# A change to a kernel

A Trainium2 kernel in raw Bass. Each change is traced through the code before it is run; then its result is given, and at the end why.

## The inputs

From the reference program:

~~~python
kernel_name = 'mk_seq_postln_d2_jaxref_r8_462d90'
~~~

The reference program's inputs, by name, type and shape:

~~~text
L0_attn_x: float32 [4, 1024, 128]
L0_attn_gamma: float32 [128]
L0_attn_w_q: float32 [128, 1024]
L0_attn_w_kv: float32 [128, 2048]
L0_attn_null_kv: float32 [16, 4, 64]
L0_attn_q_scale: float32 [64]
L0_attn_k_scale: float32 [64]
L0_attn_w_out: float32 [1024, 128]
L0_ffn_router_w: float32 [8, 128]
L0_ffn_gate_w: float32 [8, 352, 128]
L0_ffn_up_w: float32 [8, 352, 128]
L0_ffn_down_w: float32 [8, 128, 352]
L1_attn_q_weight: float32 [128, 16, 8]
L1_attn_v_weight: float32 [128, 16, 8]
L1_attn_out_w: float32 [128, 128]
L1_attn_out_b: float32 [128]
L1_ffn_gate_w: float32 [128, 16]
L1_ffn_gate_b: float32 [16]
L1_ffn_shared_wg: float32 [128, 64]
L1_ffn_shared_wu: float32 [128, 64]
L1_ffn_shared_wd: float32 [64, 128]
L1_ffn_experts_wg: float32 [16, 128, 64]
L1_ffn_experts_wu: float32 [16, 128, 64]
L1_ffn_experts_wd: float32 [16, 64, 128]
~~~

## The kernel

This version passes the check below. Parts that the changes do not touch are left out, as marked.

~~~python
from contextlib import ExitStack
import numpy as np
import concourse.bass as bass
from concourse import mybir
F32 = mybir.dt.float32
BF16 = mybir.dt.bfloat16
I32 = mybir.dt.int32
U32 = mybir.dt.uint32
ALU = mybir.AluOpType
ACT = mybir.ActivationFunctionType
AX = mybir.AxisListType
P = 128
NB, SEQ, D = 4, 1024, 128
TT = SEQ // P
H, DH = 16, 64
NNULL = 2
HG = 4
NG = H // HG
TURNS = NB * NG
KW = HG * DH
NKEY = SEQ + NNULL
# ... lines 22 to 29 left out
EPS = 1e-5
CREDIT = 1
# ... lines 32 to 34 left out
CH = NB * P
# ... lines 36 to 42 left out
TAB = HG * NKT + TT * HG
# ... lines 44 to 46 left out
def constants():
    sl = slopes()
    p = np.arange(P)[:, None, None]
    jt = np.arange(TT)
# ... lines 51 to 63 left out
    selr = np.zeros((4, 2, 3, 4, 2, DH), np.float32)
# ... lines 65 to 74 left out
    blk = np.zeros((P, P), np.float32)
    for h in range(H1):
        blk[h * DH1:(h + 1) * DH1, h * DH1:(h + 1) * DH1] = DH1 ** -0.5
    rank = np.concatenate([np.tile(E0 - np.arange(E0), NB), np.tile(E1 - np.arange(E1), NB)])
# ... lines 79 to 87 left out
def build(nc, a, out):
    ctx = ExitStack()
    with ctx:
        def sb(name, shape, dt=F32, scope=ctx):
            return scope.enter_context(nc.sbuf_tensor(name, shape, dt))
        def ps(name, shape, dt=F32, scope=ctx):
            return scope.enter_context(nc.psum_tensor(name, shape, dt))
        X = sb("X", [P, TT, NB, D])
        idf = sb("idf", [P, P])
        idb = sb("idb", [P, P], BF16)
        rank = sb("rank", [P, NB * (E0 + E1)])
        half = sb("half", [P, 2, 64])
        rw0 = sb("rw0", [P, E0])
        w1q = sb("w1q", [P, 2, D])
        ow1 = sb("ow1", [P, D])
        xn = sb("xn", [P, NB, D])
        zero = sb("zero", [P, D])
        st_zy = ctx.enter_context(nc.semaphore("st_zy"))
        st_z, zero_ok = ctx.enter_context(nc.semaphore("st_z")), ctx.enter_context(nc.semaphore("zero_ok"))
# ... lines 107 to 143 stand in the diff
        yg = nc.dram_tensor("yg", (E0 * FULL + GAP, D), F32).ap()
        spent = []
        with ExitStack() as sc:
            def s1(name):
                spent.append(nc.alloc_semaphore(name))
                return spent[-1]
            wt = sb("wts", [P, 2, 3 * KW], F32, sc)
            wo = sb("wo", [P, 2, 2, D], F32, sc)
            tabs = sb("tabs", [P, NG, TAB], F32, sc)
            GK = sb("GK", [P, NKEY], BF16, sc)
            E = sb("E", [P, TT, 2, 2, DH], BF16, sc)
            selr = sb("selr", [6 * HG, 4, P], BF16, sc)
            nvt = sb("nvt", [NNULL, NG, KW], F32, sc)
            nkT = sb("nkT", [P, 2 * NG, NNULL], F32, sc)
            scl = sb("scl", [P, 3], F32, sc)
            sums = sb("sums", [P, 2, 32], F32, sc)
# ... lines 160 to 162 left out
            w1qt = sb("w1qt", [P, D], F32, sc)
            w1v = sb("w1v", [P, D], F32, sc)
            w1m = sb("w1m", [P, D], F32, sc)
            blk = sb("blk", [P, D], F32, sc)
            nks = sb("nks", [H * NNULL, 2, DH], F32, sc)
            nk2 = sb("nk2", [H * NNULL, 2, DH], F32, sc)
            nkss = sb("nkss", [H * NNULL, 2], F32, sc)
            gam = sb("gam", [P, 1], F32, sc)
            xnt = nc.dram_tensor("xnt", (P, NB, TT, P), F32).ap()
            xnst = sb("xnst", [P, 2, NB, P], F32, sc)
            xT = sb("xT", [P, 2, NKEY], F32, sc)
# ... lines 174 to 182 left out
            RT = sb("RT", [6 * HG, SEQ], BF16, sc)
            GQ = sb("GQ", [P, 2, 2, SEQ], BF16, sc)
            QT = sb("QT", [P, 2, 2, SEQ], F32, sc)
            KT = sb("KT", [P, 2, 2, NKEY], F32, sc)
            V = sb("V", [P, 2, NKT, KW], F32, sc)
            Psum = sb("Psum", [P, 2, 2, SEQ], F32, sc)
            Pr = [sb(f"P{i}", [P, 2, NQ[i + 1]], F32, sc) for i in range(4)]
            OT = sb("OT", [P, 2, SEQ], F32, sc)
            rden = sb("rden", [P, 2, 4, 4], F32, sc)
            part = sb("part", [P, 2, 2, 4, D], F32, sc)
# ... lines 193 to 204 stand in the diff
            sq_ok, bd_ok, rn_ok, r_ok, e_ok = s1("sq_ok"), s1("bd_ok"), s1("rn_ok"), s1("r_ok"), s1("e_ok")
            tab_ok, nk_ok = s1("tab_ok"), s1("nk_ok")
            qk, exp_ok, cut, pv, add_ok, ot_ok = s1("qk"), s1("exp_ok"), s1("cut"), s1("pv"), s1("add_ok"), s1("ot_ok")
            summed, x_sum = s1("summed"), s1("x_sum")
# ... lines 209 to 212 left out
            AT = {"P00": "0b", "P01": "0b", "P02": "1b", "P03": "2a", "N0": "3b", "T0": "4b", "V3": "4b", "P10": "5a", "P11": "5b",
# ... lines 214 to 216 left out
            BANK = dict(zip(AT, (0, 1, 1, 0, 0, 0, 1, 1, 0, 1, 0, 1, 0, 1, 0, 1, 1, 0, 0, 1, 0, 1, 1, 0, 1, 0, 0, 1)))
            PREP = tuple(AT)
            PROJ = (("P00", "P01", "P02", "P03"), ("P10", "P11", "P12", "P13"))
            NORMS, TURNED, EDGE, ROOTS = ("N0", "N1"), ("T0", "T1"), ("E0", "E1"), ("R0", "R1")
# ... lines 221 to 225 left out
            def prepared(n, k):
                return len(PREP) * n + PREP.index(k) + 1
            def emptied(n, k):
                same = [j for j in PREP if BANK[j] == BANK[k]]
                return len(same) * n + same.index(k) + 1
            def formed(t, p, j):
# ... lines 232 to 268 stand in the diff
                def clear(t):
                    sp.dma_start(xg.rearrange("(t p r) d -> p t r d", t=TURNS, p=P)[:, bass.ds(t, 1)].rearrange("p t r d -> p (t r) d"),
# ... lines 271 to 294 stand in the diff
                    bank = BANK[k]
                    t = n - 1
                    if not alone and k in PAIR_BEFORE:
                        p, j = PAIR_BEFORE[k]
# ... lines 299 to 301 left out
                    before = [j for j in PREP[:PREP.index(k)] if BANK[j] == bank]
                    if before:
                        pe.wait_ge(prep_ev[bank], emptied(n, before[-1]))
                    elif not isinstance(n, int) or n:
                        pe.wait_ge(prep_ev[bank], emptied(n - 1, SPREAD[1][2 + bank]))
                def project(n, r, lap, c, j, alone):
# ... lines 308 to 316 stand in the diff
                    free_for_prep(n, k, alone)
                    pe.wait_ge(sq_ok, 8 * n + 4 * c + 4)
                    for j in range(4):
                        last = nc.tensor.matmul(W[BANK[k]][32 * j:32 * j + 32, :], sums[:, j % 2, :], sq[:, j, :], start=True, stop=True)
                    last.then_inc(prep_mm, 1)
                def norms_turned(n, c, alone):
                    k = TURNED[c]
                    free_for_prep(n, k, alone)
                    pe.wait_ge(prep_ev[BANK[NORMS[c]]], emptied(n, NORMS[c]))
                    for u in range(4):
                        last = nc.tensor.transpose(W[BANK[k]][:, u * P:(u + 1) * P], rows_n[:, u * P:(u + 1) * P], idf[:])
                    last.then_inc(prep_mm, 1)
                def vals(n, r, j, alone):
                    k = VALS[j]
                    free_for_prep(n, k, alone)
# ... lines 332 to 338 stand in the diff
                    last.then_inc(prep_mm, 1)
                def edges(n, c, alone):
                    k = EDGE[c]
                    free_for_prep(n, k, alone)
                    pe.wait_ge(e_ok, 14 * n + 7 * c + 7)
                    w = W[BANK[k]][:].bitcast(BF16).rearrange("p (a n) -> p a n", a=2)
                    for p in range(2):
                        for u in range(4):
                            last = nc.tensor.transpose(w[:, p, u * P:(u + 1) * P], E[:, 4 * c + u, p].rearrange("p a d -> p (a d)"), idb[:])
                    last.then_inc(prep_mm, 1)
                def roots(n, r, c, alone):
                    k = ROOTS[c]
                    free_for_prep(n, k, alone)
                    pe.wait_ge(r_ok, 10 * n + 5 * c + 5)
                    w = W[BANK[k]][:].bitcast(BF16)
# ... lines 354 to 360 stand in the diff
                    free_for_prep(n, k, alone)
                    if j == 0:
                        pe.wait_ge(prep_ev[BANK[ROOTS[c]]], emptied(n, ROOTS[c]))
                    nc.tensor.matmul(W[BANK[k]][:], selr[:, j, :], RT[:, 512 * c:512 * c + 512], start=True, stop=True).then_inc(prep_mm, 1)
                def prepare(n, r, lap, at, alone=False):
                    for c in range(2):
                        for j in range(4):
                            if AT[PROJ[c][j]] == at:
                                project(n, r, lap, c, j, alone)
# ... lines 370 to 384 left out
                def scores(t, r, p, jt):
# ... lines 386 to 390 left out
                    if jt == 0:
                        for k in SPREAD[1][2 * p:2 * p + 2]:
                            pe.wait_ge(prep_ev[BANK[k]], emptied(t, k))
                    lag = 2 if jt >= 6 else 1
                    for c in range(0, n, 512):
                        w = min(512, n - c)
                        for hh in range(2):
                            d = slice(hh * DH, (hh + 1) * DH)
                            if c == 0:
                                pe.wait_ge(exp_ok, 2 * STEPS * t + 2 * (STEPS + s - lag) + hh + 1)
# ... lines 401 to 409 left out
                def values(t, r, p, jt):
                    s = p * NKT + jt
                    m = min(P, NKEY - jt * P)
                    if s == 0:
                        pe.wait_ge(prep_ev[BANK["R0"]], emptied(t, "R0"))
                        pe.wait_ge(prep_ev[BANK["V2"]], emptied(t, "V2"))
                    if jt == 0:
                        pe.wait_ge(ot_ok, CREDIT + 4 * t + 2 * p)
# ... lines 418 to 427 left out
                def masses(t, p, ahead):
# ... lines 429 to 438 left out
                    last.then_inc(out_mm, 1)
                def masses_turned(t, p, ahead):
# ... lines 441 to 449 left out
                    last.then_inc(out_mm, 1)
                def outputs(t, r, lap, p, half_, ahead):
                    if half_ == 0 and p == 0:
                        pe.wait_ge(ld_wo[r], 16 * (lap + 1))
# ... lines 454 to 459 left out
                    pe.wait_ge(ot_ok, CREDIT + 4 * t + 2 * p + half_ + 1)
                    hold(pe)
                    for u in range(4):
                        at = half_ * 512 + u * P
                        for hh in range(2):
                            d = slice(hh * DH, (hh + 1) * DH)
                            last = nc.tensor.matmul(W[hh][:, u * P:(u + 1) * P], OT[d, p, at:at + P], wo[d, r, p, :], start=True, stop=True)
                            if u == 3:
                                last.then_inc(out_mm, 1)
                def turn(t, r, lap, ahead):
                    past = not isinstance(t, int) or t
                    for s in range(STEPS):
# ... lines 472 to 486 left out
                        elif past:
# ... lines 488 to 492 left out
                        if ahead:
                            prepare(t + 1, 1 - r, lap + r, f"{s}b")
                def finish(t, r):
                    values(t, r, 1, NKT - 1)
                    masses(t, 1, False)
# ... lines 498 to 526 stand in the diff
                    turn(2 * i + 2, 0, i + 1, True)
                turn(TURNS - 1, 1, TURNS // 2 - 1, False)
# ... lines 529 to 535 stand in the diff
                    act.wait_ge(prep_mm, prepared(n, k))
                    if not isinstance(n, int) or n:
                        act.wait_ge(prep_ev[BANK[SPREAD[c][j]]], emptied(n - 1, SPREAD[c][j]))
                    hold(act)
                    nc.scalar.copy(raw[:, c, j, :], W[BANK[k]][:]).then_inc(prep_ev[BANK[k]], 1)
                def square(n, c, j):
                    k = PROJ[c][j]
                    act.wait_ge(prep_ev[BANK[k]], emptied(n, k))
                    if c == 1:
                        act.wait_ge(prep_mm, prepared(n, NORMS[0]))
                    elif not isinstance(n, int) or n:
                        act.wait_ge(prep_mm, prepared(n - 1, NORMS[1]))
                    hold(act)
                    nc.scalar.activation(sq[:, j, :], raw[:, c, j, :], ACT.Square).then_inc(sq_ok, 1)
                def edges_out(n, r, c):
                    k = EDGE[c]
                    act.wait_ge(prep_mm, prepared(n, k))
                    nc.scalar.copy(GQ[:, r, :, 512 * c:512 * c + 512],
                                   W[BANK[k]][:].bitcast(BF16).rearrange("p (a n) -> p a n", a=2)).then_inc(prep_ev[BANK[k]], 1)
# ... lines 555 to 562 left out
                def weights(t, r, p, jt):
# ... lines 564 to 568 left out
                    if jt == 0:
                        act.wait_ge(out_mm, formed(t - 1, p, 0))
# ... lines 571 to 576 left out
                    for hh in range(2):
                        act.wait_ge(qk, 2 * STEPS * t + 2 * s + hh + 1)
                        hold(act)
                        nc.scalar.activation(probs(p, jt)[0:m, hh, 0:n], S[hh][0:m, at:at + n], ACT.Exp,
                                             bias=keyb[0:m, r, (2 * p + hh) * NKT + jt:(2 * p + hh) * NKT + jt + 1]).then_inc(exp_ok, 1)
                def pair_out(t, p):
                    act.wait_ge(pv, STEPS * t + STEPS + (p + 1) * NKT)
                    act.wait_ge(out_mm, formed(t - 1, p, 5))
                    for k in range(2):
                        hold(act)
                        nc.scalar.copy(OT[:, p, k * 512:(k + 1) * 512], O[:, k * 512:(k + 1) * 512]).then_inc(ot_ok, 1)
                def turn(t, r, ahead):
                    for s in range(STEPS):
                        weights(t, r, s // NKT, s % NKT)
                        if s == 0 and (not isinstance(t, int) or t):
                            pair_out(t - 1, 1)
                        if ahead:
# ... lines 594 to 613 stand in the diff
                    turn(2 * i + 2, 0, True)
                turn(TURNS - 1, 1, False)
                pair_out(TURNS - 1, 1)
            @block.vector
            def _(dve):
                credit(dve, *out_ev)
                dve.sem_inc(add_ok, PAST_ADD)
                dve.sem_inc(x_sum, PAST_SUM)
                def rows_out(n, c):
                    k = NORMS[c]
                    dve.wait_ge(prep_mm, prepared(n, k))
                    nc.vector.tensor_copy(rows_n[:], W[BANK[k]][:]).then_inc(prep_ev[BANK[k]], 1)
                def norms_out(n, c):
                    k = TURNED[c]
                    dve.wait_ge(prep_mm, prepared(n, k))
# ... lines 629 to 633 left out
                    nc.vector.tensor_scalar(nm[:, c, :, 0:2 * HG].rearrange("p u (j h) -> p u j h", j=4), w[:, :, :, 0:2], 1e-24, None,
                                            ALU.max).then_inc(prep_ev[BANK[k]], 1)
                def vals_out(n, r, j):
                    k = VALS[j]
                    dve.wait_ge(prep_mm, prepared(n, k))
                    nc.vector.tensor_copy(V[:, r, 2 * j:2 * j + 2, :].rearrange("p a n -> p (a n)"), W[BANK[k]][:]).then_inc(prep_ev[BANK[k]], 1)
                def parts(n, c):
                    dve.wait_ge(rn_ok, 8 * n + 4 * c + 4)
                    if not isinstance(n, int) or n:
                        dve.wait_ge(prep_mm, prepared(n - 1, ROOTS[c]))
# ... lines 644 to 648 left out
                    nc.vector.tensor_tensor(heads(ee[:, 0]), rn[:, c, :, 0:2 * HG].rearrange("p u (j h) -> p u j h", j=4)[:, :, 0:4:2],
                                            heads(rn[:, c, :, 2 * HG:]), ALU.mult).then_inc(e_ok, 1)
# ... lines 651 to 653 left out
                    nc.vector.tensor_tensor(ee[:, 1].rearrange("p u h -> p (u h)"),
                                            tabs[:, bass.ds(n % NG, 1), ga:ga + 4 * HG].rearrange("p a n -> p (a n)"),
                                            ee[:, 0].rearrange("p u h -> p (u h)"), ALU.subtract).then_inc(e_ok, 1)
                    for k in range(2):
                        dve.wait_ge(r_ok, rk + 2 * k + 1)
                        hold(dve)
                        nc.vector.tensor_tensor(rres[:, k], own if k == 0 else rres[:, 0], R[:, at:at + 4, :, k], ALU.subtract).then_inc(r_ok, 1)
                        dve.wait_ge(e_ok, ek + 2 * k + 2)
                        hold(dve)
                        nc.vector.tensor_copy(E[:, at:at + 4, :, :, k], heads(ee[:, k + 1])).then_inc(e_ok, 1)
# ... lines 664 to 668 left out
                        nc.vector.tensor_tensor(heads(ee[:, k + 2]), heads(ee[:, k + 1]), E[:, at:at + 4, :, :, k], ALU.subtract).then_inc(e_ok, 1)
                    dve.wait_ge(e_ok, ek + 6)
                    hold(dve)
                    nc.vector.tensor_copy(E[:, at:at + 4, :, :, 2], heads(ee[:, 3])).then_inc(e_ok, 1)
                def roots_out(n, r, c):
                    k = ROOTS[c]
                    dve.wait_ge(prep_mm, prepared(n, k))
                    if c == 0:
                        nc.vector.tensor_copy(V[0:NNULL, r, NKT - 1, :], W[BANK[k]][0:NNULL, KW:2 * KW])
                    nc.vector.tensor_copy(RT[:, 512 * c:512 * c + 512], W[BANK[k]][0:6 * HG, 0:256].bitcast(BF16)).then_inc(prep_ev[BANK[k]], 1)
                def scale(n, r, c, j):
                    k = SPREAD[c][j]
                    dve.wait_ge(prep_mm, prepared(n, k))
                    dve.wait_ge(prep_ev[BANK[PROJ[c][j]]], emptied(n, PROJ[c][j]))
                    hold(dve)
                    if j % 2 == 0:
                        nc.vector.scalar_tensor_tensor(QT[:, r, j // 2, 512 * c:512 * c + 512], raw[:, c, j, :], scl[:, 2:3], W[BANK[k]][:],
                                                       ALU.mult, ALU.mult).then_inc(prep_ev[BANK[k]], 1)
# ... lines 687 to 709 left out
                def add(t, p, jt):
# ... lines 711 to 719 left out
                    nc.vector.tensor_tensor(x, x, probs(p, jt)[0:m, :, 0:NQ[jt]], ALU.add).then_inc(add_ok, 1)
                def masses_out(t, p):
                    dve.wait_ge(out_mm, formed(t, p, 0))
                    hold(dve)
                    nc.vector.tensor_copy(rows_d[:], W[0][:]).then_inc(out_ev[0], 1)
                def shares_out(t, p):
                    dve.wait_ge(out_mm, formed(t, p, 1))
                    hold(dve)
                    nc.vector.reciprocal(rden[:, p], W[1][:].rearrange("p (u j x) -> p u j x", u=4, j=4)[:, :, :, 0]).then_inc(out_ev[1], 1)
                def outputs_out(t, p, half_):
                    for hh in range(2):
                        dve.wait_ge(out_mm, formed(t, p, 2 + 2 * half_ + hh))
# ... lines 732 to 735 left out
                        nc.vector.tensor_tensor(part[:, half_, hh], W[hh][:].rearrange("p (u d) -> p u d", u=4),
                                                rden[:, p, :, 2 * half_ + hh].unsqueeze(2).broadcast_to([P, 4, D]),
                                                ALU.mult).then_inc(out_ev[hh], 1)
                def gather(t, p, half_):
# ... lines 740 to 743 left out
                    nc.vector.tensor_tensor(part[:, half_, 0], part[:, half_, 0], part[:, half_, 1], ALU.add).then_inc(summed, 1)
# ... lines 745 to 747 left out
                    nc.vector.tensor_tensor(x, x, part[:, half_, 0], ALU.add).then_inc(x_sum, 1)
                def turn(t, r, ahead):
                    past = not isinstance(t, int) or t
                    for s in range(STEPS):
# ... lines 752 to 777 left out
                        if late:
                            add(t, (s - 1) // NKT, (s - 1) % NKT)
                def finish(t):
                    add(t, 1, NKT - 1)
# ... lines 782 to 787 left out
                        gather(t, 1, half_)
                nc.vector.memset(zero[:], 0.0).then_inc(zero_ok, 1)
                nc.vector.memset(half[:, 0, :], -0.5)
# ... lines 791 to 804 stand in the diff
                dve.wait_ge(scale_ok, 1)
                nc.vector.tensor_scalar(sums[:, 0, 2:4], sums[:, 0, 0:2], scl[:, 2:3], scl[:, 2:3], ALU.mult, ALU.mult).then_inc(consts, 1)
                nc.vector.tensor_tensor(nks[:, 1, :], nks[:, 0, :], nks[:, 0, :], ALU.mult).then_inc(null_ss, 1)
                dve.wait_ge(null_ss, 1)
                nc.vector.tensor_reduce(nkss[:, 0:1], nks[:, 1, :], AX.X, ALU.add).then_inc(null_ss, 1)
                dve.wait_ge(null_ss, 2)
                nc.vector.tensor_scalar(nkss[:, 0:1], nkss[:, 0:1], 1e-24, None, ALU.max).then_inc(null_ss, 1)
# ... lines 812 to 817 stand in the diff
                nc.vector.tensor_copy(w1q[:, 1, :], S[1][:, 0:D]).then_inc(m_ok, 1)
# ... lines 819 to 824 stand in the diff
                    turn(2 * i + 2, 0, True)
                turn(TURNS - 1, 1, False)
                finish(TURNS - 1)
            @block.gpsimd
            def _(pool):
                def tables(n, r):
                    pool.wait_ge(exp_ok, 2 * STEPS * n)
                    hold(pool)
                    nc.gpsimd.tensor_copy(keyb[:, r], tabs[:, bass.ds(n % NG, 1), 0:HG * NKT].rearrange("p a n -> p (a n)")).then_inc(tab_ok, 1)
                    nc.gpsimd.tensor_copy(KT[:, r, :, 0:NNULL], nkT[:, bass.ds((n % NG) * 2, 2), :]).then_inc(nk_ok, 1)
                def root(n, c, u):
                    if u == 0:
                        pool.wait_ge(prep_ev[BANK[TURNED[c]]], emptied(n, TURNED[c]))
# ... lines 838 to 841 left out
                    nc.gpsimd.tensor_tensor(rn[:, c, u], nm[:, c, u], powers, ALU.pow).then_inc(rn_ok, 1)
# ... lines 843 to 846 left out
                def cut_future(t, p, jt):
                    s = p * NKT + jt
                    m = min(P, NKEY - jt * P)
                    w = min(P - (NNULL if jt == 0 else 0), NQ[jt])
                    pool.wait_ge(exp_ok, 2 * STEPS * t + 2 * STEPS + 2 * s + 2)
                    hold(pool)
                    own = probs(p, jt)[0:m, :, 0:w]
                    nc.gpsimd.affine_select(own, own, [[0, 2], [1, w]], ALU.is_ge, 0.0, base=NNULL if jt == 0 else 0,
                                            channel_multiplier=-1).then_inc(cut, 1)
                def turn(t, r, ahead):
                    past = not isinstance(t, int) or t
                    if ahead:
                        tables(t + 1, 1 - r)
                    for s in range(STEPS):
                        cut_future(t, s // NKT, s % NKT)
# ... lines 862 to 872 stand in the diff
                nc.gpsimd.tensor_copy(KT[:, 0, :, 0:NNULL], nkT[:, 0:2, :]).then_inc(nk_ok, 1)
                for s in range(STEPS):
                    prepare(0, s)
                turn(0, 0, True)
                for i in range(TURNS // 2 - 1):
                    turn(2 * i + 1, 1, True)
                    turn(2 * i + 2, 0, True)
                turn(TURNS - 1, 1, False)
# ... lines 881 to 896 left out
        def first_of(dve, vals, top, eq, key, mkey, hot, s, n, rk, w):
            shape = [P, NB, w]
            nc.vector.tensor_reduce(top, vals, AX.X, ALU.max).then_inc(s, 1)
# ... lines 900 to 902 left out
            nc.vector.tensor_tensor(key, eq, rk, ALU.mult).then_inc(s, 1)
            dve.wait_ge(s, 5 * n + 3)
            nc.vector.tensor_reduce(mkey, key, AX.X, ALU.max).then_inc(s, 1)
            dve.wait_ge(s, 5 * n + 4)
            nc.vector.tensor_tensor(hot, key, mkey.unsqueeze(2).broadcast_to(shape), ALU.is_equal).then_inc(s, 1)
        with ExitStack() as sc:
# ... lines 909 to 915 stand in the diff
            jays = routes[:, E0 + TT * NB:E0 + TT * NB + NBLK]
            below = routes[:, E0 + TT * NB + NBLK:].rearrange("p (e f) -> p e f", e=E0)
            tri = sb("tri", [P, 2, P], BF16, sc)
            xts = sb("xts0", [P, 2, CH], F32, sc)
# ... lines 920 to 931 left out
            which = sb("which", [P, 3, NBLK], F32, sc)
# ... lines 933 to 962 left out
            def since(engine, sem, n, scale=1):
                if not isinstance(n, int) or n > 0:
                    engine.wait_ge(sem, scale * n)
            @block.sync
            def _(sp):
                for dst, src in ((routes, "c_route"), (tri, "c_tri")):
                    sp.dma_start(dst[:], a[src].bitcast(dst.dtype)).then_inc(ld_r, 16)
# ... lines 970 to 974 left out
                for dst, src in ((gw1, "gw1"), (uw1, "uw1"), (dw1, "dw1"), (sel1, "c_sel1")):
                    sp.dma_start(dst[:], a[src].bitcast(dst.dtype)).then_inc(ld_3, 16)
                sp.wait_ge(cnt, 9)
                sp.wait_ge(put, 16 * TT * NB)
                sp.wait_ge(st_zy, 16 * TURNS)
# ... lines 980 to 999 left out
            def _(pe):
                def turned(c):
                    pe.wait_ge(norms[c % 2].done, nr(c) + 1)
                    if c >= 2:
                        pe.wait_ge(t_ok, c - 1)
                    for b in range(NB):
                        last = nc.tensor.transpose(T[c % 2][:, b * P:(b + 1) * P], X[:, c, b, :], idf[:])
                    last.then_inc(t_mm, 1)
# ... lines 1008 to 1103 left out
            def _(dve):
# ... lines 1105 to 1110 left out
                def place_of(c):
                    dve.wait_ge(rk_mm, c + 1)
                    dve.wait_ge(hold_ok, c + 1)
                    nc.vector.tensor_tensor(spot[:, 0], RK[c % 2][:, 0:NB * E0].rearrange("p (b e) -> p b e", b=NB),
                                            held[:].unsqueeze(1).broadcast_to([P, NB, E0]), ALU.add).then_inc(rk_ok, 1)
                    dve.wait_ge(rk_ok, c + 1)
                    nc.vector.tensor_tensor(spot[:, 1], spot[:, 0], hot0[:, c % 2], ALU.mult).then_inc(spot_ok, 1)
                    nc.vector.tensor_tensor(held[:], held[:], TOT[c % 2][:, 0:E0], ALU.add).then_inc(hold_ok, 1)
                    dve.wait_ge(spot_ok, c + 1)
                    with nc.allow_low_precision("row numbers"):
                        nc.vector.tensor_reduce(place[:, c, :], spot[:, 1], AX.X, ALU.add).then_inc(dst_ok, 1)
# ... lines 1122 to 1135 left out
                nc.vector.tensor_tensor(count[:], held[:], eoff, ALU.subtract).then_inc(cnt, 1)
# ... lines 1137 to 1140 left out
                nc.vector.tensor_reduce(blocks_of[:], over[:], AX.X, ALU.add).then_inc(cnt, 1)
                dve.wait_ge(cnt, 3)
                nc.vector.tensor_tensor(cums[:], blocks_of[:].unsqueeze(1).broadcast_to([P, E0, E0]), below, ALU.mult).then_inc(cnt, 1)
                dve.wait_ge(cnt, 4)
                nc.vector.tensor_reduce(cum[:], cums[:], AX.X, ALU.add).then_inc(cnt, 1)
# ... lines 1146 to 1150 left out
                nc.vector.tensor_reduce(which[:, 0, :], past[:, 0], AX.X, ALU.add).then_inc(cnt, 1)
                dve.wait_ge(cnt, 7)
                nc.vector.tensor_reduce(which[:, 1, :], past[:, 1], AX.X, ALU.add)
                nc.vector.scalar_tensor_tensor(which[:, 2, :], which[:, 0, :], float(FULL // P), jays, ALU.mult, ALU.add).then_inc(cnt, 1)
                dve.wait_ge(cnt, 8)
                nc.vector.tensor_scalar(e_of[:], which[:, 0, :], float(E0 - 1), None, ALU.min)
                nc.vector.tensor_tensor(r_of[:], which[:, 2, :], which[:, 1, :], ALU.subtract).then_inc(cnt, 1)
                for k in range(2):
                    nc.vector.memset(HP[k][KB0[-1][1]:P, (NK0 - 1) * P:NK0 * P], 0.0)
                def step(s, ph, lap):
                    if real(s + 1):
# ... lines 1162 to 1165 left out
                        nc.vector.tensor_tensor(hid[:, k, :], sg[:, k, :], U[k][:, 0:I0], ALU.mult).then_inc(hid_ok, 1)
# ... lines 1167 to 1173 left out
            def _(pool):
                def put_chunk(c):
                    pool.wait_ge(dst_ok, c + 1)
                    for b in range(NB):
                        nc.gpsimd.indirect_dma_start(xg, bass.IndirectOffsetOnAxis(place[:, c, b:b + 1], 0), X[:, c, b, :], None).then_inc(put, 16)
                pool.wait_ge(st_z, 16 * TURNS)
                for c in range(4):
                    norms[c % 2].pool(pool, nr(c))
                for c in range(TT):
                    if c + 4 < TT:
                        norms[c % 2].pool(pool, nr(c + 4))
                    put_chunk(c)
# ... lines 1186 to 1192 stand in the diff
            comb1 = sb("comb1", [3 * NE1, 2, CH], BF16, sc)
            xts = sb("xts", [P, CH], F32, sc)
            sg = sb("sg", [P, 2, CH], F32, sc)
            hid = sb("hid", [P, 2, CH], F32, sc)
            ys = sb("ys", [P, CH], F32, sc)
# ... lines 1198 to 1217 left out
            wt = sb("wt", [P, 3, NB, NE1], F32, sc)
# ... lines 1219 to 1225 left out
            W = ps("W3", [P, 2, CH], F32, sc)
# ... lines 1227 to 1247 left out
            def slots(after, second, second_end):
# ... lines 1249 to 1258 left out
            def _(sp):
                for c in range(TT):
                    sp.wait_ge(norm1.done, n4(c) + 1)
                    sp.dma_start(out[:, c], X[:, c]).then_inc(st_out, 16)
# ... lines 1263 to 1565 left out
def credit(engine, *signals):
    for signal in signals:
        engine.sem_inc(signal, CREDIT)
def hold(engine):
    engine.nop(nofuse=True)
def layout(x):
# ... lines 1572 to 1578 left out
        for k, (at, rows) in enumerate(KB0):
# ... lines 1580 to 1589 left out
    return {
        "x": f(x["L0_attn_x"].reshape(NB, TT, P, D).transpose(2, 1, 0, 3)),
        "gamma": f(x["L0_attn_gamma"].reshape(P, 1)),
        "q_scale": f(np.tile(x["L0_attn_q_scale"], 2).reshape(P, 1)), "k_scale": f(np.tile(x["L0_attn_k_scale"], 2).reshape(P, 1)),
# ... lines 1594 to 1620 left out
~~~

## The check

Each version is built for the chip and then run in the instruction-level simulator with its race detector on. The run must end, and the outputs must be finite and agree with the reference within bounds. A version can fail by a data race, a semaphore race, a deadlock, NaN or inf, wrong values, a read of memory that it has not written, or a refusal by the build. The simulator fills memory that was never written with NaN and refuses most reads of bytes that still belong to an earlier tile.

## Change 1, to the kernel above

~~~diff
--- before.py
+++ after.py
@@ -107,37 +107,41 @@
         def chunk(t, c):
             return t[:, bass.ds(c, 1), :, :].rearrange("p a b d -> p (a b) d")
         class Norm:
-            def __init__(self, name):
+            def __init__(self, name, slots=1):
                 s = lambda n: ctx.enter_context(nc.semaphore(f"{name}_{n}"))
+                self.slots = slots
                 self.stats, self.mean, self.var, self.root, self.done = (
                     s("stats"), s("mean"), s("var"), s("root"), s("done"))
-                self.stat, self.mv = sb(f"{name}_stat", [P, NB, 6]), sb(f"{name}_mv", [P, NB, 2])
-                self.vareps, self.rstd = sb(f"{name}_vareps", [P, NB]), sb(f"{name}_rstd", [P, NB])
+                self.stat, self.mv = sb(f"{name}_stat", [P, slots, NB, 6]), sb(f"{name}_mv", [P, slots, NB, 2])
+                self.vareps, self.rstd = sb(f"{name}_vareps", [P, slots, NB]), sb(f"{name}_rstd", [P, slots, NB])
+            def slot(self, n):
+                return n % self.slots if self.slots > 1 else 0
             def vector_stats(self, dve, src, n):
                 for b in range(NB):
-                    last = nc.vector.bn_stats(self.stat[:, b, :], src[:, b, :])
+                    last = nc.vector.bn_stats(self.stat[:, self.slot(n), b, :], src[:, b, :])
                 last.then_inc(self.stats, 1)
                 dve.wait_ge(self.stats, n + 1)
                 hold(dve)
                 for b in range(NB):
-                    last = nc.vector.bn_aggr(self.mv[:, b, :], self.stat[:, b, :])
+                    last = nc.vector.bn_aggr(self.mv[:, self.slot(n), b, :], self.stat[:, self.slot(n), b, :])
                 last.then_inc(self.mean, 1)
                 dve.wait_ge(self.mean, n + 1)
-                nc.vector.tensor_scalar(self.vareps[:], self.mv[:, :, 1], EPS, None, ALU.add).then_inc(self.var, 1)
+                nc.vector.tensor_scalar(self.vareps[:, self.slot(n)], self.mv[:, self.slot(n), :, 1], EPS, None, ALU.add).then_inc(self.var, 1)
             def vector_apply(self, dve, src, dst, n):
                 dve.wait_ge(self.root, n + 1)
                 for b in range(NB):
-                    last = nc.vector.tensor_scalar(dst[:, b, :], src[:, b, :], self.mv[:, b, 0:1],
-                                                   self.rstd[:, b:b + 1], ALU.subtract, ALU.mult)
+                    last = nc.vector.tensor_scalar(dst[:, b, :], src[:, b, :], self.mv[:, self.slot(n), b, 0:1],
+                                                   self.rstd[:, self.slot(n), b:b + 1], ALU.subtract, ALU.mult)
                 last.then_inc(self.done, 1)
             def vector(self, dve, src, dst, n):
                 self.vector_stats(dve, src, n)
                 self.vector_apply(dve, src, dst, n)
             def pool(self, pool, n):
                 pool.wait_ge(self.var, n + 1)
-                nc.gpsimd.tensor_tensor(self.rstd[:], self.vareps[:], half[:, 0, 0:NB], ALU.pow).then_inc(self.root, 1)
+                nc.gpsimd.tensor_tensor(self.rstd[:, self.slot(n)], self.vareps[:, self.slot(n)], half[:, 0, 0:NB], ALU.pow).then_inc(self.root, 1)
         norm = Norm("norm")
         norm1 = Norm("norm1")
+        first = Norm("first", TT)
         NBLK = 40
         FULL = NB * SEQ
         xg = nc.dram_tensor("xg", (E0 * FULL + GAP, D), F32).ap()
@@ -193,12 +197,12 @@
             S = [ps(f"S{i}", [P, SEQ], F32, sc) for i in range(2)]
             O = ps("O", [P, SEQ], F32, sc)
             W = [ps(f"W{i}", [P, 512], F32, sc) for i in range(2)]
-            ld_x, ld_w, ld_c, ld_f = s1("ld_x"), s1("ld_w"), s1("ld_c"), s1("ld_f")
+            ld_x, ld_w, ld_c, ld_f = [s1(f"ld_x{b}") for b in range(NB)], s1("ld_w"), s1("ld_c"), s1("ld_f")
             ld_xw, ld_wo = [s1(f"ld_xw{i}") for i in range(2)], [s1(f"ld_wo{i}") for i in range(2)]
             consts = s1("consts")
             scale_ok, null_ss, null_rn, null_k, null_t, null_te = (
                 s1("scale_ok"), s1("null_ss"), s1("null_rn"), s1("null_k"), s1("null_t"), s1("null_te"))
-            st_xn, xnt_mm, xnt_ok = s1("st_xn"), s1("xnt_mm"), s1("xnt_ok")
+            st_xn, xnt_mm, xnt_ok, ld_rows = [s1(f"st_xn{i}") for i in range(2)], s1("xnt_mm"), s1("xnt_ok"), s1("ld_rows")
             g_mm, g_ok, m_mm, m_ok = s1("g_mm"), s1("g_ok"), s1("m_mm"), s1("m_ok")
             prep_mm, prep_ev = s1("prep_mm"), [s1(f"prep_ev{i}") for i in range(2)]
             out_mm, out_ev = s1("out_mm"), [s1(f"out_ev{i}") for i in range(2)]
@@ -232,37 +236,23 @@
                 return PAST_OUT + 12 * t + 6 * p + j + 1
             def stored(t, p, bank, j):
                 return CREDIT + 6 * t + 3 * p + j
-            first = [norm, norm1]
+            AHEAD = 4
+            AT_LAPS = {6: (2, 3), 9: (4, 5), 13: (6, 7)}
+            DVE_LAPS = {4: (2, 3), 9: (4, 5), 13: (6, 7)}
+            ACT_LAPS = {7: (2, 3), 10: (4, 5), 14: (6, 7)}
+            def half_of(h):
+                return X[:, 4 * (h % 2):4 * (h % 2) + 4, h // 2, :]
             xns0 = [xn[:], Psum[:, 1, 0, 0:CH].rearrange("p (b d) -> p b d", b=NB)]
             def bcast(ap, shape):
                 return ap.broadcast_to(shape)
             block = sc.enter_context(nc.Block())
             @block.sync
             def _(sp):
-                credit(sp, st_xn)
-                sp.dma_start(idf[:], a["c_idf"]).then_inc(ld_f, 16)
-                sp.dma_start(gam[:], a["gamma"]).then_inc(ld_f, 16)
-                for c in range(TT):
-                    sp.dma_start(X[:, c], a["x"][:, c]).then_inc(ld_x, 16)
-                for dst, src in ((idb, "c_idb"), (rank, "c_rank"), (tabs, "c_tab"), (GK, "c_gk"), (E, "c_edge"), (selr, "c_selr")):
-                    sp.dma_start(dst[:], a[src].bitcast(dst.dtype)).then_inc(ld_c, 16)
-                sp.dma_start(scl[:, 0:1], a["q_scale"]).then_inc(ld_c, 16)
-                sp.dma_start(scl[:, 1:2], a["k_scale"]).then_inc(ld_c, 16)
-                sp.dma_start(sums[:], a["c_pair"]).then_inc(ld_c, 16)
-                sp.dma_start(nks[:, 0, :], a["null_k"]).then_inc(ld_c, 16)
-                sp.dma_start(nvt[:], a["null_v"]).then_inc(ld_c, 16)
-                for dst, src in ((w1q[:, 0, :], "w1_q"), (ow1[:], "w1_o"), (rw0[:], "rw0"),
-                                 (w1qt[:], "w1_q_t"), (w1v[:], "w1_v"), (blk[:], "c_blk")):
-                    sp.dma_start(dst, a[src]).then_inc(ld_w, 16)
-                with sp.Fori(0, TT // 2) as i:
-                    for r in range(2):
-                        c = 2 * i + r
-                        sp.wait_ge(xnt_ok, CREDIT + c + 1)
-                        sp.dma_start(xnt[:, :, bass.ds(c, 1), :].rearrange("p b a n -> p (b a) n"), xnst[:, r]).then_inc(st_xn, 16)
-                sp.wait_ge(st_xn, CREDIT + 16 * TT)
-                def load_rows(n, r):
-                    sp.dma_start(xT[:, r, NNULL:NKEY].rearrange("p (c n) -> p c n", n=P),
-                                 xnt[:, bass.ds(n // NG, 1)].rearrange("p a c n -> p (a c) n")).then_inc(ld_xw[r], 16)
+                def load_batch(b):
+                    sp.dma_start(X[:, :, b, :], a["x"][:, :, b, :]).then_inc(ld_x[b], 16)
+                def load_rows(b):
+                    sp.dma_start(xT[:, b % 2, NNULL:NKEY].rearrange("p (c n) -> p c n", n=P), xnt[:, b]).then_inc(ld_rows, 16)
+                def load_weights(n, r):
                     sp.dma_start(wt[:, r, :], a["w_qkv"][:, bass.ds(n % NG, 1), :].rearrange("p a n -> p (a n)")).then_inc(ld_xw[r], 16)
                 def load_out(n, r):
                     sp.dma_start(wo[:, r], a["w_out"][:, bass.ds((n % NG) * 2, 2), :]).then_inc(ld_wo[r], 16)
@@ -271,24 +261,46 @@
                                  zero[:].unsqueeze(1).broadcast_to([P, ZR, D])).then_inc(st_z, 16)
                     sp.dma_start(yg.rearrange("(t p r) d -> p t r d", t=TURNS, p=P)[:, bass.ds(t, 1)].rearrange("p t r d -> p (t r) d"),
                                  zero[:].unsqueeze(1).broadcast_to([P, ZR, D])).then_inc(st_zy, 16)
-                for r in range(2):
-                    load_rows(r, r)
-                    load_out(r, r)
+                load_batch(0)
+                sp.dma_start(idf[:], a["c_idf"]).then_inc(ld_f, 16)
+                sp.dma_start(gam[:], a["gamma"]).then_inc(ld_f, 16)
+                load_weights(0, 0)
+                sp.dma_start(scl[:, 0:1], a["q_scale"]).then_inc(ld_c, 16)
+                sp.dma_start(scl[:, 1:2], a["k_scale"]).then_inc(ld_c, 16)
+                sp.dma_start(sums[:], a["c_pair"]).then_inc(ld_c, 16)
+                sp.dma_start(nks[:, 0, :], a["null_k"]).then_inc(ld_c, 16)
+                sp.dma_start(nvt[:], a["null_v"]).then_inc(ld_c, 16)
+                load_batch(1)
+                for dst, src in ((idb, "c_idb"), (tabs, "c_tab"), (selr, "c_selr"), (rank, "c_rank"), (GK, "c_gk"), (E, "c_edge")):
+                    sp.dma_start(dst[:], a[src].bitcast(dst.dtype)).then_inc(ld_c, 16)
+                for dst, src in ((w1q[:, 0, :], "w1_q"), (ow1[:], "w1_o"), (rw0[:], "rw0"),
+                                 (w1qt[:], "w1_q_t"), (w1v[:], "w1_v"), (blk[:], "c_blk")):
+                    sp.dma_start(dst, a[src]).then_inc(ld_w, 16)
+                load_batch(2)
+                load_batch(3)
+                load_weights(1, 1)
+                load_out(0, 0)
+                load_out(1, 1)
+                for h in range(AHEAD, TT):
+                    sp.wait_ge(xnt_ok, h + 1)
+                    sp.dma_start(xnt[:, h // 2, 4 * (h % 2):4 * (h % 2) + 4, :], xnst[:, h % 2]).then_inc(st_xn[h % 2], 16)
                 sp.wait_ge(zero_ok, 1)
                 clear(TURNS - 2)
                 clear(TURNS - 1)
-                with sp.Fori(0, TURNS // 2 - 1) as i:
-                    for r in range(2):
-                        t = 2 * i + r
-                        sp.wait_ge(prep_mm, prepared(t, ROOTS[0]))
-                        load_rows(t + 2, r)
-                        clear(t)
-                        sp.wait_ge(out_mm, formed(t, 1, 5))
-                        load_out(t + 2, r)
+                for r in range(2):
+                    sp.wait_ge(st_xn[r], 16 * (TT - AHEAD) // 2)
+                for t in range(TURNS - 2):
+                    r = t % 2
+                    sp.wait_ge(prep_mm, prepared(t, ROOTS[0]))
+                    load_weights(t + 2, r)
+                    if t in (NG - 1, 2 * NG - 1):
+                        load_rows(t // NG + 2)
+                    clear(t)
+                    sp.wait_ge(out_mm, formed(t, 1, 5))
+                    load_out(t + 2, r)
             LDC, LDW = 16 * 11, 16 * 6
             @block.tensor
             def _(pe):
-                credit(pe, xnt_mm)
                 pe.sem_inc(pv, STEPS)
                 pe.sem_inc(out_mm, PAST_OUT)
                 def free_for_prep(n, k, alone):
@@ -308,9 +320,13 @@
                     k = PROJ[c][j]
                     free_for_prep(n, k, alone)
                     if c == 0 and j == 0:
-                        pe.wait_ge(ld_xw[r], 32 * (lap + 1))
+                        pe.wait_ge(ld_xw[r], 16 * (lap + 1))
+                    if n < NG // 2 * AHEAD and n % NG == 0:
+                        pe.wait_ge(xnt_ok, 2 * (n // NG) + c + 1)
+                    elif n % NG == 0 and c == 0 and j == 0:
+                        pe.wait_ge(ld_rows, 16 * (n // NG - AHEAD // 2 + 1))
                     at = (j % 2) * KW + (j // 2) * P
-                    nc.tensor.matmul(W[BANK[k]][:], wt[:, r, at:at + P], xT[:, r, NNULL + 512 * c:NNULL + 512 * c + 512],
+                    nc.tensor.matmul(W[BANK[k]][:], wt[:, r, at:at + P], xT[:, n // NG % 2, NNULL + 512 * c:NNULL + 512 * c + 512],
                                      start=True, stop=True).then_inc(prep_mm, 1)
                 def norms(n, c, alone):
                     k = NORMS[c]
@@ -332,7 +348,7 @@
                     for i in range(2):
                         o = W[BANK[k]][:, i * KW:(i + 1) * KW]
                         jt = 2 * j + i
-                        last = nc.tensor.matmul(o, xT[:, r, jt * P:(jt + 1) * P], wt[:, r, 2 * KW:], start=True, stop=jt > 0)
+                        last = nc.tensor.matmul(o, xT[:, n // NG % 2, jt * P:(jt + 1) * P], wt[:, r, 2 * KW:], start=True, stop=jt > 0)
                         if jt == 0:
                             nc.tensor.matmul(o, idf[0:NNULL, :], nvt[:, bass.ds(n % NG, 1), :].rearrange("k a n -> k (a n)"),
                                              start=False, stop=True)
@@ -354,7 +370,7 @@
                     for u in range(4):
                         last = nc.tensor.transpose(w[0:6 * HG, u * P:(u + 1) * P], R[:, 4 * c + u].rearrange("p a b -> p (a b)"), idb[:])
                     if c == 0:
-                        last = nc.tensor.matmul(W[BANK[k]][0:NNULL, KW:2 * KW], xT[:, r, SEQ:NKEY], wt[:, r, 2 * KW:], start=True, stop=True)
+                        last = nc.tensor.matmul(W[BANK[k]][0:NNULL, KW:2 * KW], xT[:, n // NG % 2, SEQ:NKEY], wt[:, r, 2 * KW:], start=True, stop=True)
                     last.then_inc(prep_mm, 1)
                 def spread(n, c, j, alone):
                     k = SPREAD[c][j]
@@ -498,29 +514,33 @@
                     masses_turned(t, 1, False)
                     outputs(t, r, 0, 1, 0, False)
                     outputs(t, r, 0, 1, 1, False)
+                def turned(h):
+                    pe.wait_ge(first.done, h + 1)
+                    if h >= 2:
+                        pe.wait_ge(xnt_ok, h - 1)
+                    for b in range(NB):
+                        last = nc.tensor.transpose(S[h % 2][:, b * P:(b + 1) * P], xns0[h % 2][:, b, :], idf[:])
+                    last.then_inc(xnt_mm, 1)
                 pe.wait_ge(ld_f, 32)
-                with pe.Fori(0, TT // 2) as i:
-                    for r in range(2):
-                        c = 2 * i + r
-                        pe.wait_ge(first[r].done, i + 1)
-                        pe.wait_ge(xnt_ok, CREDIT + 2 * i)
-                        for b in range(NB):
-                            last = nc.tensor.transpose(S[r][:, b * P:(b + 1) * P], xns0[r][:, b, :], idf[:])
-                        last.then_inc(xnt_mm, 1)
-                pe.wait_ge(ld_c, LDC)
-                pe.wait_ge(ld_w, LDW)
-                pe.wait_ge(xnt_ok, CREDIT + TT)
-                pe.wait_ge(null_k, 1)
-                nc.tensor.transpose(O[:, 0:H * NNULL], nk2[:].rearrange("p a d -> p (a d)"), idf[0:H * NNULL, 0:H * NNULL]).then_inc(null_t, 1)
-                nc.tensor.matmul(S[0][:, 0:D], w1q[:, 0, :], w1v[:], start=True, stop=True).then_inc(g_mm, 1)
-                pe.wait_ge(g_ok, 1)
-                nc.tensor.matmul(S[1][:, 0:D], w1qt[:], w1m[:], start=True, stop=True).then_inc(m_mm, 1)
-                pe.wait_ge(m_ok, 1)
-                pe.wait_ge(null_te, 2)
-                pe.wait_ge(consts, 3)
+                turned(0)
+                turned(1)
                 for s in range(STEPS + 1):
                     prepare(0, 0, 0, f"{s}a", True)
                     prepare(0, 0, 0, f"{s}b", True)
+                    if s == 2:
+                        pe.wait_ge(ld_c, LDC)
+                        pe.wait_ge(ld_w, LDW)
+                        pe.wait_ge(null_k, 1)
+                        nc.tensor.transpose(O[:, 0:H * NNULL], nk2[:].rearrange("p a d -> p (a d)"), idf[0:H * NNULL, 0:H * NNULL]).then_inc(null_t, 1)
+                        nc.tensor.matmul(S[0][:, 0:D], w1q[:, 0, :], w1v[:], start=True, stop=True).then_inc(g_mm, 1)
+                        pe.wait_ge(g_ok, 1)
+                        nc.tensor.matmul(S[1][:, 0:D], w1qt[:], w1m[:], start=True, stop=True).then_inc(m_mm, 1)
+                        pe.wait_ge(m_ok, 1)
+                        pe.wait_ge(null_te, 2)
+                        pe.wait_ge(consts, 3)
+                    for h in AT_LAPS.get(s, ()):
+                        turned(h)
+                pe.wait_ge(xnt_ok, TT)
                 turn(0, 0, 0, True)
                 for i in range(TURNS // 2 - 1):
                     turn(2 * i + 1, 1, i, True)
@@ -529,7 +549,7 @@
                 finish(TURNS - 1, 1)
             @block.scalar
             def _(act):
-                credit(act, xnt_ok, ot_ok)
+                credit(act, ot_ok)
                 act.sem_inc(exp_ok, 2 * STEPS)
                 def evict(n, c, j):
                     k = PROJ[c][j]
@@ -594,20 +614,29 @@
                             prepare(t + 1, 1 - r, s)
                         if s == NKT:
                             pair_out(t, 0)
+                def settled(h):
+                    act.wait_ge(xnt_mm, h + 1)
+                    if h < AHEAD:
+                        at = NNULL + 512 * (h % 2)
+                        to = xT[:, h // 2, at:at + 512].rearrange("p (b n) -> p b n", b=NB)
+                    else:
+                        to = xnst[:, h % 2]
+                        if h >= AHEAD + 2:
+                            act.wait_ge(st_xn[h % 2], 16 * ((h - AHEAD) // 2))
+                    nc.scalar.activation(to, S[h % 2][:, 0:CH].rearrange("p (b n) -> p b n", b=NB), ACT.Copy,
+                                         scale=gam[:, 0:1]).then_inc(xnt_ok, 1)
                 act.wait_ge(ld_f, 32)
-                with act.Fori(0, TT // 2) as i:
-                    for r in range(2):
-                        c = 2 * i + r
-                        act.wait_ge(xnt_mm, CREDIT + c + 1)
-                        act.wait_ge(st_xn, CREDIT + 32 * i)
-                        nc.scalar.activation(xnst[:, r], S[r][:, 0:CH].rearrange("p (b n) -> p b n", b=NB), ACT.Copy,
-                                             scale=gam[:, 0:1]).then_inc(xnt_ok, 1)
-                act.wait_ge(null_t, 1)
-                src = O[:, 0:H * NNULL].rearrange("p (g h k) -> p g h k", g=2 * NG, h=2)
-                for hh in range(2):
-                    nc.scalar.copy(nkT[hh * DH:(hh + 1) * DH], src[hh * DH:(hh + 1) * DH, :, hh, :]).then_inc(null_te, 1)
+                settled(0)
+                settled(1)
                 for s in range(STEPS):
                     prepare(0, 0, s)
+                    if s == 2:
+                        act.wait_ge(null_t, 1)
+                        src = O[:, 0:H * NNULL].rearrange("p (g h k) -> p g h k", g=2 * NG, h=2)
+                        for hh in range(2):
+                            nc.scalar.copy(nkT[hh * DH:(hh + 1) * DH], src[hh * DH:(hh + 1) * DH, :, hh, :]).then_inc(null_te, 1)
+                    for h in ACT_LAPS.get(s, ()):
+                        settled(h)
                 turn(0, 0, True)
                 for i in range(TURNS // 2 - 1):
                     turn(2 * i + 1, 1, True)
@@ -791,14 +820,11 @@
                 nc.vector.memset(half[:, 1, :], 0.5).then_inc(consts, 1)
                 nc.vector.memset(ones[:], 1.0)
                 nc.vector.memset(xT[:, :, 0:NNULL], 0.0).then_inc(consts, 1)
-                dve.wait_ge(ld_x, 16 * TT)
-                with dve.Fori(0, TT // 2) as i:
-                    for r in range(2):
-                        first[r].vector_stats(dve, chunk(X, 2 * i + r), i)
-                    dve.wait_ge(xnt_mm, CREDIT + 2 * i)
-                    hold(dve)
-                    for r in range(2):
-                        first[r].vector_apply(dve, chunk(X, 2 * i + r), xns0[r], i)
+                dve.wait_ge(ld_x[0], 16)
+                for h in range(2):
+                    first.vector_stats(dve, half_of(h), h)
+                for h in range(2):
+                    first.vector_apply(dve, half_of(h), xns0[h], h)
                 dve.wait_ge(ld_c, LDC)
                 dve.wait_ge(ld_w, LDW)
                 nc.vector.scalar_tensor_tensor(scl[:, 2:3], scl[:, 0:1], ATT_SCALE, scl[:, 1:2], ALU.mult, ALU.mult).then_inc(scale_ok, 1)
@@ -812,6 +838,10 @@
                 dve.wait_ge(null_rn, 1)
                 nc.vector.tensor_scalar(nk2[:], nks[:, 0, :].unsqueeze(1).broadcast_to([H * NNULL, 2, DH]), nkss[:, 1:2], None,
                                         ALU.mult).then_inc(null_k, 1)
+                for h in range(2, TT):
+                    if h % 2 == 0:
+                        dve.wait_ge(ld_x[h // 2], 16)
+                    first.vector_stats(dve, half_of(h), h)
                 dve.wait_ge(g_mm, 1)
                 nc.vector.tensor_tensor(w1m[:], S[0][:, 0:D], blk[:], ALU.mult).then_inc(g_ok, 1)
                 dve.wait_ge(m_mm, 1)
@@ -819,6 +849,10 @@
                 for s in range(STEPS + 1):
                     prepare(0, 0, f"{s}a")
                     prepare(0, 0, f"{s}b")
+                    for h in DVE_LAPS.get(s, ()):
+                        dve.wait_ge(xnt_mm, h - 1)
+                        hold(dve)
+                        first.vector_apply(dve, half_of(h), xns0[h % 2], h)
                 turn(0, 0, True)
                 for i in range(TURNS // 2 - 1):
                     turn(2 * i + 1, 1, True)
@@ -862,11 +896,12 @@
                         if ahead:
                             prepare(t + 1, s)
                 pool.wait_ge(consts, 1)
-                with pool.Fori(0, TT // 2) as i:
-                    for r in range(2):
-                        first[r].pool(pool, i)
+                for h in range(2):
+                    first.pool(pool, h)
                 pool.wait_ge(null_ss, 3)
                 nc.gpsimd.tensor_tensor(nkss[:, 1:2], nkss[:, 0:1], half[0:H * NNULL, 0, 0:1], ALU.pow).then_inc(null_rn, 1)
+                for h in range(2, TT):
+                    first.pool(pool, h)
                 pool.wait_ge(ld_c, LDC)
                 pool.wait_ge(null_te, 2)
                 nc.gpsimd.tensor_copy(keyb[:, 0], tabs[:, 0, 0:HG * NKT]).then_inc(tab_ok, 1)
@@ -909,7 +944,7 @@
             def s3(name):
                 return ctx.enter_context(nc.semaphore(name))
             norms = [norm, norm1]
-            nr = lambda c: TT // 2 + c // 2
+            nr = lambda c: c // 2
             routes = sb("routes", [P, E0 + TT * NB + NBLK + E0 * E0], F32, sc)
             eoff = routes[:, 0:E0]
             steps = routes[:, E0:E0 + TT * NB]
@@ -1186,7 +1221,7 @@
         with ExitStack() as sc:
             def s4(name):
                 return ctx.enter_context(nc.semaphore(name))
-            n2, n3, n4 = (lambda c: TT + 2 * c), (lambda c: TT + 2 * c + 1), (lambda c: TT + c)
+            n2, n3, n4 = (lambda c: TT // 2 + 2 * c), (lambda c: TT // 2 + 2 * c + 1), (lambda c: TT // 2 + c)
             NP = len(PAIRS)
             yin = sb("yin", [P, 2, NB, D], F32, sc)
             XT = sb("XT", [P, 2, CH], F32, sc)
~~~

### Trace

1. Hunks in order.
   - `Norm` gains `slots`; `stat`, `mv`, `vareps`, `rstd` get a slot axis; `first = Norm("first", TT)` is new.
   - Semaphores: `ld_x` becomes four, `st_xn` two, and `ld_rows` is new.
   - Lap tables, `half_of` and `AHEAD = 4` replace `first = [norm, norm1]`.
   - Sync: loads reordered; `xnt` written only for h = 4..7; `load_rows(b)` split from `load_weights`; the turn loop unrolled.
   - PE: `project`, `vals`, `roots` read `xT[:, n // NG % 2]`; transposes `turned(h)` spread over laps; the null/g/m work moved to s == 2.
   - ACT: `settled(h)` writes `xT` or `xnst`; the null copy moved to s == 2.
   - DVE and Pool: stats, apply and pow unrolled over h.
   - Later phases: `nr`, `n2`, `n3`, `n4` rebased.

2. Norm counts. `norm` and `norm1` no longer serve phase 1, so each starts at 0. The routing phase uses `nr(c) = c // 2`, 0..3 on each. The next uses `TT // 2 + 2 * c` = 4, 6, ... and `TT // 2 + c` = 4, 5, ... The old bases were 4 and 8, so every printed base drops by 4. With `slots == 1`, `slot` returns 0 and runtime indices need no modulo.

3. Batch layout. `half_of(h)` is `X[:, 4*(h%2):4*(h%2)+4, h//2, :]`, shape [128,4,128]: four token chunks of batch h//2. For h = 0 it is batch 0, chunks 0..3, loaded by `load_batch(0)`. The four transposes fill `S[h % 2][:, 0:512]`, and `settled` puts them at column `NNULL + 512 * (h % 2)` of `xT[:, h // 2]`. For h = 5, `xnst[:, 1]` goes to `xnt[:, 2, 4:8, :]`, [128,4,128] on both sides. `load_rows(2)` copies `xnt[:, 2]` to `xT[:, 0, 2:1026]`. All shapes agree.

4. Load counts. `ld_c` gets 2 scl, sums, nks, nvt, then 6 more: 11 DMAs, equal to `LDC = 16 * 11`. `ld_w` gets 6. `ld_f` gets 2, and 32 is awaited. `ld_xw[r]` gets one DMA per lap: n = 0 waits 16, n = 2 waits 32, matching `16 * (lap + 1)`. DVE waits `ld_x[h // 2]` at each even h, separate semaphores, so one batch cannot fill another's count.

5. Does PE read half 1 of batch 0 too early? V3 is at "4b", before P10 at "5a", which holds the first explicit `xnt_ok >= 2`. V3 reads `xT` columns 768..1023, written by `settled(1)`. ACT runs `settled(0)`, `settled(1)`, then the evictions. P02 in W1 waits for P01's eviction through `prep_ev`, and the Trainium skill's ScalarE queue is strict FIFO, so that increment follows `settled(1)`. PE also waits `null_te >= 2` at s == 2, from still later ACT copies. V3 comes after both.

6. Other early PE operands. P00..P03 need `wt` (the `ld_xw` wait) and half 0 (`xnt_ok >= 1`). N0 at 3b needs `sums` with its scaled columns, and `consts >= 3` is passed at s == 2. The null columns of `xT` come from a memset counted in `consts`. `nvt`, `idb` and `selr` sit behind `ld_c`, also passed at s == 2.

7. PSUM reuse of S. `g_mm` writes S[0] after `xnt_ok >= 1`; `m_mm` writes S[1] after step 5's chain has put `settled(1)` behind. `turned(2)` at lap 6 writes S[0]; DVE's read of S[0] is closed by `g_ok`, and its read of S[1] by `m_ok`. Then h = 4 waits `xnt_ok >= 3` and h = 7 waits `xnt_ok >= 6`, each the settling of h − 2. Scores start after `xnt_ok >= TT`.

8. xns0 reuse. DVE waits `xnt_mm >= h - 1`: h = 2 waits 1, h = 7 waits 6, each the transpose of h − 2. The second buffer lies in `Psum[:, 1, 0]`; turn 0's additions consume exponentials of scores issued after `turned(7)`, so they cannot overtake it. Mean and rstd live in per-h slots, so running stats 2..7 early overwrites nothing.

9. Can the laps lock? PE at s == 2 needs `null_k`; DVE reaches it after stats 0, 1 and applies 0, 1, and Pool supplies `root` 1, 2 before `null_rn`. DVE then does stats 2..7, needing only loads, and waits `g_mm`; PE supplies it. ACT supplies `null_te` after its lap 2, whose PE pieces at 0b..2a are issued. `turned(2)` at PE lap 6 needs DVE lap 4. `turned(4)` at PE lap 9 needs DVE lap 9 and `settled(2)` of ACT lap 7, fed by PE lap 6. `turned(6)` at lap 13 needs `settled(4)` of ACT lap 10, fed by PE lap 9. ACT lap 14 needs `st_xn[0] >= 16`; Sync issues that at `xnt_ok >= 5`. No cycle appears; the bodies of the ACT and DVE `prepare` are left out.

10. xnst and xnt. `settled(6)` waits `st_xn[0] >= 16`, the h = 4 store; `settled(7)` waits the h = 5 store on `st_xn[1]`. Sync waits 32 on both before any `load_rows`, so the DRAM read follows the full stores.

11. xT overwrite. `load_rows(2)` is issued at t = 3 after `prepared(3, ROOTS[0])`. Slot 0 serves n = 0..3 and again n = 8..11. R0 holds the read of the last two columns of `xT`, and the old code reloaded `xT` and `wt` at this same point of each turn; from `BANK` and `AT` the projections and values precede R0, though part of the list is left out. At t = 7 slot 1 (n = 4..7) is reloaded likewise.

12. Is `ld_rows` ambiguous? Two DMAs share it: PE waits 16 at n = 8 and 32 at n = 12. The skill warns that two in flight on one semaphore can mix their counts. The second is issued at Sync t = 7, after `out_mm >= formed(6, 1, 5)` of t = 6. That last output of turn 6 is formed inside PE's turn 7, since ACT's `pair_out(6, 1)` follows its step-0 weights and the masses and turned masses come first. P00 of n = 8 is at "0b" of that turn, so its wait should precede the second issue. The exact steps of the outputs are left out, but six pieces cannot plausibly all fit before 0b. The counts do not mix.

13. Resources. `first` adds 768 + 256 + 128 + 128 = 1280 bytes per partition, small; the total cannot be formed from the printed lines. Ten more semaphores are added; the printed names leave the sum below the 256 on the core, of which some are reserved, as far as visible.

14. Weighing: no fault is found. The riskiest access is V3's read of half 1 without its own `xnt_ok` wait, closed by the `prep_ev` wait on ACT evictions; the next is the shared `ld_rows`, closed by `sp.wait_ge(out_mm, formed(t, 1, 5))`. The forecast is a pass, with some doubt over the hidden prepare schedules and space.

Verdict before the run: it passes the check (chance of passing: 77 in 100).

### Result

The version passed the check. It also gave the right result on a Trainium2 chip.

## Why change 1 passed

A near version failed with a semaphore race:

~~~text
SemaphoreRace: Activation (I-7743) waits for semaphore $136 st_xn >= 16, which can be met by SP (I-80) (incremented it to 16) and also by SP (I-82) (incremented it to 32): on hardware the wait may pass after either.
~~~

From that version to this one:

~~~diff
--- before.py
+++ after.py
@@ -203,5 +203,5 @@
             scale_ok, null_ss, null_rn, null_k, null_t, null_te = (
                 s1("scale_ok"), s1("null_ss"), s1("null_rn"), s1("null_k"), s1("null_t"), s1("null_te"))
-            st_xn, xnt_mm, xnt_ok, ld_rows = s1("st_xn"), s1("xnt_mm"), s1("xnt_ok"), s1("ld_rows")
+            st_xn, xnt_mm, xnt_ok, ld_rows = [s1(f"st_xn{i}") for i in range(2)], s1("xnt_mm"), s1("xnt_ok"), s1("ld_rows")
             g_mm, g_ok, m_mm, m_ok = s1("g_mm"), s1("g_ok"), s1("m_mm"), s1("m_ok")
             prep_mm, prep_ev = s1("prep_mm"), [s1(f"prep_ev{i}") for i in range(2)]
@@ -284,9 +284,10 @@
                 for h in range(AHEAD, TT):
                     sp.wait_ge(xnt_ok, h + 1)
-                    sp.dma_start(xnt[:, h // 2, 4 * (h % 2):4 * (h % 2) + 4, :], xnst[:, h % 2]).then_inc(st_xn, 16)
+                    sp.dma_start(xnt[:, h // 2, 4 * (h % 2):4 * (h % 2) + 4, :], xnst[:, h % 2]).then_inc(st_xn[h % 2], 16)
                 sp.wait_ge(zero_ok, 1)
                 clear(TURNS - 2)
                 clear(TURNS - 1)
-                sp.wait_ge(st_xn, 16 * (TT - AHEAD))
+                for r in range(2):
+                    sp.wait_ge(st_xn[r], 16 * (TT - AHEAD) // 2)
                 for t in range(TURNS - 2):
                     r = t % 2
@@ -622,5 +623,5 @@
                         to = xnst[:, h % 2]
                         if h >= AHEAD + 2:
-                            act.wait_ge(st_xn, 16 * (h - AHEAD - 1))
+                            act.wait_ge(st_xn[h % 2], 16 * ((h - AHEAD) // 2))
                     nc.scalar.activation(to, S[h % 2][:, 0:CH].rearrange("p (b n) -> p b n", b=NB), ACT.Copy,
                                          scale=gam[:, 0:1]).then_inc(xnt_ok, 1)
~~~

The easiest place to break is the reuse of the two `xnst` slots. `settled(6)` overwrites slot 0, which the h = 4 store may still be reading. By then the h = 5 store can be in flight too, since Sync issues it at `xnt_ok >= 6`, which `settled(5)` gives.

The near version put both stores on one `st_xn`, and ACT waited for 16 at h = 6. Its message says that this wait can be met by SP (I-80), to 16, and by SP (I-82), to 32. These are likely the h = 4 and h = 5 stores.

The Trainium skill's DMA page gives the hardware reason. A DMA's 16 increments come from up to 16 engines that finish independently, so two DMAs in flight can fill one count together. It asks for one semaphore per in-flight slot.

Here `.then_inc(st_xn[h % 2], 16)` and `act.wait_ge(st_xn[h % 2], 16 * ((h - AHEAD) // 2))` do that. At h = 6 the wait is `st_xn[0] >= 16`, and at h = 7 it is `st_xn[1] >= 16`. The other increments of these semaphores belong to the h = 6 and h = 7 stores. Sync issues those only at `xnt_ok >= 7` and `>= 8`, after the ACT writes that follow the waits. Sync then waits for 32 on each, the full total of two stores, before any `load_rows`.

The trace in hindsight. The forecast was right. Step 10 decides it: it ties each `xnst` reuse to its own store's semaphore. It leaves out why the h = 6 store cannot meet the wait for 16: that store is issued only at `xnt_ok >= 7`. Step 12 used the mixed-count rule for `ld_rows` but did not apply it to `st_xn`, and step 14 ranked V3 as the riskiest access.

Step 9 (the ACT and DVE `prepare` bodies), step 11 (part of the preparation order), step 12 ("cannot plausibly all fit before 0b") and step 13 (the space total) rested on left-out lines or a guess. The pass settles these doubts for the check. The chip result was right, but does not prove that no race exists.

To carry over. When a change lets two DMA stores from alternating slots be in flight together, check that each slot has its own semaphore, or that the wait on a shared one asks for the full total of both stores, and that the slot's next store is issued only after the wait for the previous one has passed, or after the previous store's full count has arrived.
